# A change to a kernel

A Trainium2 kernel in Tile. Each change is traced through the code before it is run; then its result is given, and at the end why.

## The inputs

The reference program's inputs, by name, type and shape:

~~~text
x: float32 [4, 32, 128, 128]
L0_conv_norm1_w: float32 [1]
L0_conv_norm1_b: float32 [1]
L0_conv_Kcw: float32 [1, 32, 32, 17, 2]
L0_conv_Ksw: float32 [32, 1]
L0_conv_Qcw: float32 [1, 32, 32, 17, 2]
L0_conv_Qsw: float32 [32, 1]
L0_conv_Vcw: float32 [1, 32, 32, 17, 2]
L0_conv_Vsw: float32 [32, 1]
L0_conv_Pcw: float32 [32, 1, 64, 33, 2]
L0_conv_Psw: float32 [1, 32]
L0_conv_attn_w: float32 [1]
L0_conv_attn_b: float32 [1]
L0_conv_norm2_w: float32 [1]
L0_conv_norm2_b: float32 [1]
L0_conv_m0cw: float32 [1, 1, 64, 33, 2]
L0_conv_m0sw: float32 [1, 1]
L0_conv_m1cw: float32 [1, 1, 64, 33, 2]
L0_conv_m1sw: float32 [1, 1]
L0_conv_mon_w: float32 [1]
L0_conv_mon_b: float32 [1]
L1_attn_W1: float32 [256, 16]
L1_attn_b1: float32 [16]
L1_attn_w2: float32 [16, 1]
L1_attn_b2: float32 [1]
L1_ffn_router_w: float32 [128, 8]
L1_ffn_router_b: float32 [8]
L1_ffn_expert_w: float32 [8, 128, 128]
L1_ffn_expert_b: float32 [8, 128]
~~~

## The kernel

This version passes the check below. Parts that the changes do not touch are left out, as marked.

~~~python
import numpy as np
import concourse.bass as bass
import concourse.tile as tile
from concourse import mybir
from concourse.masks import make_identity
F32 = mybir.dt.float32
AF = mybir.ActivationFunctionType
ALU = mybir.AluOpType
AX = mybir.AxisListType
PSUM = bass.MemoryType.PSUM
P = 128
B, T, H, C = 4, 32, 128, 128
NH = 32
KX, KY = 64, 33
KA = 17
GI = 8
NPIX = H * C
A = 16
GROUP_SIZES = (6, 5, 5)
DSCALE = 128.0
NE = 8
IC = 1024
NB = IC // P
QC = 512
QB = QC // P
(N1W, N1B, AW, AB, N2W, N2B, MW, MB, S0, S1, B2) = range(11)
B1, W2, RB = 11, 27, 43
NSMALL = 51
# ... lines 29 to 59 left out
NX = 1 + 3 * KY
NCONST = 192 + 128 + 2 * NX + 32 + 4 + 96 + 64 + P + 32
NM = KX * KY
NK = 13
def _signs():
    groups = []
    a = 0
    for m in GROUP_SIZES:
        s = np.zeros((A + 1, 2**m), np.float32)
        for n in range(2**m):
            for i in range(m):
                s[a + i, n] = -1.0 if n >> i & 1 else 1.0
        groups.append(s)
        a += m
    groups[0][A] = 1.0
    return np.concatenate(groups, 1)
def _inv_std(nc, small, out, var, eps, nhalf):
    n = out.shape[1]
    ve = small.tile([P, n], F32, name="ve", tag=f"ve{n}")
    nc.vector.tensor_scalar(ve, var, eps, None, ALU.add)
    nc.gpsimd.tensor_tensor(out, ve, nhalf.to_broadcast([P, n]), ALU.pow)
def layer0(
    tc, x, kcw, qcw, vcw, pcw, m0cw, m1cw, mcol0, heads, small_row, by_p, inv_cols, dram, x1
):
    nc = tc.nc
    pools = [tc.tile_pool(name="l0_const", bufs=1), tc.tile_pool(name="l0_ps", bufs=2, space=PSUM)]
    pools.append(tc.tile_pool(name="l0_x", bufs=2))
    const, ps, images = (p.__enter__() for p in pools)
    def load(b):
        xt = images.tile([P, T, C], F32, name=f"x_{b}", tag="x")
        for g in range(0, T, GI):
            eng = nc.sync if g % 16 == 0 else nc.scalar
            eng.dma_start(out=xt[:, g : g + GI], in_=x[b, g : g + GI].rearrange("t w c -> w t c"))
        return xt
    loaded = load(0)
    cst = const.tile([P, NCONST], F32, name="cst")
    nc.sync.dma_start(out=cst, in_=by_p)
    icol = const.tile([2 * KY, P], F32, name="icol")
    nc.sync.dma_start(out=icol, in_=inv_cols)
    at = [0]
    def columns(n):
        at[0] += n
        return cst[:, at[0] - n : at[0]]
# ... lines 103 to 107 left out
    par = const.tile([P, NSMALL], F32, name="par")
    nc.sync.dma_start(out=par, in_=small_row.partition_broadcast(P))
    ident = const.tile([P, P], F32, name="ident")
    make_identity(nc, ident)
    mean_w = const.tile([P, P], F32, name="mean_w")
    nc.vector.memset(mean_w, 0.5 / P)
    one_of_8 = const.tile([P, 39], F32, name="one_of_8")
    nc.vector.memset(one_of_8, 0.0)
    nc.vector.memset(one_of_8[:, 7:8], 1.0)
    ones = const.tile([P, P], F32, name="ones")
    nc.vector.memset(ones, 1.0)
    mcw, energy, cross = [], [], []
    for n, src in enumerate((m0cw, m1cw)):
        t = const.tile([P, KY, 2], F32, name=f"mcw{n}_raw")
        m = const.tile([P, 2], F32, name=f"mcol{n}")
# ... lines 123 to 126 left out
        w = const.tile([P, 2, KY], F32, name=f"mcw{n}")
        nc.vector.tensor_copy(w, t.rearrange("p y r -> p r y"))
        mcw.append(w)
        sq = const.tile([P, 2, KY], F32, name=f"msq{n}")
        nc.vector.tensor_mul(sq, w, w)
        en = const.tile([P, KY], F32, name=f"energy{n}")
        nc.vector.tensor_tensor(en, sq[:, 0], sq[:, 1], ALU.add)
        lone = const.tile([P, 1], F32, name=f"lone{n}")
        nc.vector.tensor_scalar(lone, en[:, 0:1], 0.5, None, ALU.mult)
        nc.vector.tensor_scalar(en, en, 2.0, None, ALU.mult)
        h = const.tile([P, 2], F32, name=f"hermitian{n}")
# ... lines 138 to 140 left out
        cr = const.tile([P, KY], F32, name=f"cross{n}")
# ... lines 142 to 151 left out
    w_re = const.tile([P, KA, NH], F32, name="w_re")
    w_im = const.tile([P, KA, NH], F32, name="w_im")
    qk = const.tile([NH, NH], F32, name="qk")
    gb = const.tile([P, 2, 2, NM], F32, name="gb")
    hs = const.tile([NH, 4], F32, name="hs")
    nc.scalar.dma_start(out=hs, in_=heads)
    ks, qs, vs, psw = (hs[:, i : i + 1] for i in range(4))
    pv = const.tile([2 * NH, 1], F32, name="pv")
    nc.scalar.dma_start(out=pv[:NH], in_=heads[:, 2:3])
    nc.scalar.dma_start(out=pv[NH:], in_=heads[:, 2:3])
    psw2 = const.tile([2 * NH, 1], F32, name="psw2")
# ... lines 163 to 165 left out
    with tc.tile_pool(name="l0_prep", bufs=1) as prep:
        def padded(src, name):
            raw = prep.tile([NH, 32, KA, 2], F32, name=f"{name}_raw")
            nc.sync.dma_start(out=raw, in_=src)
            out = []
            for ri in range(2):
                t = prep.tile([NH, KX, KA], F32, name=f"{name}_{ri}")
# ... lines 173 to 175 left out
                c0 = prep.tile([NH, KX], F32, name=f"{name}_c0_{ri}")
# ... lines 177 to 189 left out
        t1 = prep.tile([NH, KX, KA], F32, name="t1")
        t2 = prep.tile([NH, KX, KA], F32, name="t2")
        wd = prep.tile([NH, KA, 2, KX], F32, name="wd")
# ... lines 193 to 197 left out
        ):
# ... lines 199 to 206 left out
            for y0 in range(0, KA, 16):
                n = min(16, KA - y0)
                pt = ps.tile([P, 16, NH], F32, name="pt", tag="a")
# ... lines 210 to 217 left out
        qk1 = prep.tile([NH, 1], F32, name="qk1")
        nc.vector.tensor_scalar(qk1, qs, ks, 128.0, ALU.mult, ALU.mult)
        qkd = prep.tile([NH, NH], F32, name="qkd")
        nc.vector.tensor_scalar(qkd, ident[:NH, :NH], qk1, None, ALU.mult)
        ones_n = prep.tile([NH, NH], F32, name="ones_n")
        nc.vector.memset(ones_n, 1.0)
        pq = ps.tile([NH, NH], F32, name="pq", tag="a")
        nc.tensor.matmul(pq, ones_n, qkd, start=True, stop=True)
        nc.vector.tensor_copy(qk, pq)
        pw = prep.tile([NH, KX, KY, 2], F32, name="pw")
        nc.sync.dma_start(out=pw, in_=pcw)
        p1 = prep.tile([NH, KX, KA], F32, name="p1")
        nc.vector.tensor_scalar(p1, pw[:, :, :KA, 0], psw, None, ALU.add)
        gd = dram.tile([2, NH, NM], F32, name="gd")
        for ri, (b, d, op) in enumerate(
            ((v_re, v_im, ALU.subtract), (v_im, v_re, ALU.add))
        ):
            g = prep.tile([NH, KX, KY], F32, name=f"g{ri}")
# ... lines 236 to 247 left out
    work = [
        tc.tile_pool(name="l0_big", bufs=1),
        tc.tile_pool(name="l0_grp", bufs=2),
        tc.tile_pool(name="l0_small", bufs=1),
# ... lines 252 to 255 left out
    def evacuate(out, in_):
        flip[0] ^= 1
        if flip[0]:
            nc.scalar.copy(out, in_)
        else:
            nc.vector.tensor_copy(out, in_)
    def per_image(name):
        return small.tile([P, T], F32, name=name, tag=name)
    def scalars(op, name, a, b):
        out = per_image(name)
        if isinstance(b, float) or b.shape[1] == 1:
            nc.vector.tensor_scalar(out, a, b, None, op)
        else:
            nc.vector.tensor_tensor(out, a, b, op)
        return out
    def inv_std(name, var, n=T):
        ve, r, t = (one(f"{name}{k}", n) for k in ("_ve", "", "_t"))
        nc.vector.tensor_scalar(ve, var, 1e-5, None, ALU.add)
        nc.scalar.activation(r, ve, AF.Ln)
        nc.scalar.activation(r, r, AF.Exp, scale=-0.5)
        nc.vector.tensor_mul(t, r, r)
        nc.vector.tensor_mul(t, t, ve)
        nc.vector.tensor_scalar(t, t, -0.5, 1.5, ALU.mult, ALU.add)
        nc.vector.tensor_mul(r, r, t)
        return r, ve
    def stats(name, st):
        pk = small.tile([P, 2, T], F32, name="pk", tag="pk")
        sq = small.tile([P, T, 2], F32, name="pk_sq", tag="pk_sq")
        nc.vector.tensor_tensor(pk[:, 0], st[:, :, 1], st[:, :, 4], ALU.add)
        nc.vector.tensor_tensor(pk[:, 1], st[:, :, 2], st[:, :, 5], ALU.add)
        nc.vector.tensor_mul(sq, st[:, :, 1::3], st[:, :, 1::3])
        nc.vector.scalar_tensor_tensor(
            pk[:, 1], pk[:, 1], 1.0 / 64, sq[:, :, 0], ALU.mult, ALU.add
        )
        nc.vector.tensor_tensor(pk[:, 1], pk[:, 1], sq[:, :, 1], ALU.add)
        m = ps.tile([P, 2, T], F32, name="m", tag="wide")
        nc.tensor.matmul(m, mean_w, pk, start=True, stop=True)
        mean, var = per_image(f"{name}_mean"), per_image(f"{name}_var")
        nc.vector.tensor_copy(mean, m[:, 0])
        nc.vector.tensor_mul(var, mean, mean)
        nc.vector.tensor_tensor(var, m[:, 1], var, ALU.subtract)
        return mean, var
    def forward(images, c1, c2, take, change=None):
        n = c1.shape[1]
        z = grp.tile([P, GI, 192], F32, name="z", tag="z")
        for k in range(0, GI, 2):
            pz = ps.tile([P, 2, 192], F32, name="pz", tag="a")
# ... lines 303 to 307 left out
        for k in range(0, GI, 4):
            px = ps.tile([P, 4, n], F32, name="px", tag="b")
# ... lines 310 to 313 left out
    def inverse(spec, take):
        for k in range(0, GI, 4):
            pv2 = ps.tile([2 * KY, 4, P], F32, name="pv2", tag="a")
            for j in range(4):
                nc.tensor.matmul(pv2[:, j], spec[:, k + j], inv, start=True, stop=True)
            v = grp.tile([2 * KY, 4, P], F32, name="v", tag="v", bufs=3)
            evacuate(v, pv2)
            four = ps.tile([P, 4, C], F32, name="four", tag="b")
            for j in range(4):
                nc.tensor.matmul(four[:, j], v[:, j], icol, start=True, stop=True)
            take(k, four)
    def logarithms():
        tc.keep_in_program_order(nc.scalar.preload_act_table_set("natural_log_exp_and_others"))
    logarithms()
    GROUPS = range(0, T, GI)
    def sums(name, matrix, src):
        m = ps.tile(list(src.shape), F32, name=name, tag="wide")
        nc.tensor.matmul(m, matrix, src, start=True, stop=True)
        return m
    def one(name, n=1):
        return small.tile([P, n], F32, name=name, tag=name)
    def image_sums(b, xt):
        rows8 = ps.tile([64, 4, C], F32, name="rows8", tag="wide")
        for g in GROUPS:
            xx2 = grp.tile([P, GI, C], F32, name="xx2", tag="pr", bufs=6)
# ... lines 339 to 349 left out
        ev = grp.tile([64, 4, C], F32, name="ev", tag="v", bufs=3)
        nc.scalar.copy(ev, rows8)
        s12 = ps.tile([P, 2, 512], F32, name="s12", tag="wide")[:, :, :T]
# ... lines 353 to 356 left out
        sv = small.tile([P, 2, T], F32, name="sv", tag="sv")
# ... lines 358 to 366 left out
        gr, _ = inv_std("gn_r", gv, 1)
        gs = one("gs")
        nc.vector.tensor_mul(gs, gm, gr)
        both = small.tile([P, 2, 32], F32, name="both", tag="both")
        nc.vector.tensor_scalar(both[:, 0], of_group, gr, None, ALU.mult)
        nc.vector.tensor_scalar(both[:, 1], of_group, gs, -1.0, ALU.mult, ALU.mult)
        by_group = small.tile([P, 2, 32], F32, name="by_group", tag="by_group")
        nc.vector.tensor_copy(by_group, sums("bg", ones, both))
        n = 1 + 2 * KY
        colg = small.tile([P, 2, n], F32, name="colg", tag="colg")
# ... lines 377 to 388 left out
        y12 = small.tile([P, 2, T], F32, name="y12", tag="y12")
# ... lines 390 to 400 left out
        yr, _ = inv_std("n1_r", yv)
# ... lines 402 to 404 left out
    for b in range(B):
        xt = loaded
# ... lines 407 to 410 left out
        xx = big.tile([P, T, n], F32, name=f"xx_{b}", tag="xx")
        for g in GROUPS:
            def scaled(k, px):
                i = slice(g + k, g + k + 4)
                nc.vector.tensor_tensor(
                    xx[:, i], px, ysc[:, i].unsqueeze(2).to_broadcast([P, 4, n]), ALU.mult
                )
            def less_mean(z):
                nc.vector.tensor_scalar(z[:, :, 0], z[:, :, 0], m128, None, ALU.subtract)
                nc.vector.tensor_scalar(z[:, :, P], z[:, :, P], m128, None, ALU.add)
            forward([xt[:, g + t] for t in range(GI)], colg[:, 0], colg[:, 1], scaled, less_mean)
        def xi_of(yy):
            return xx[:, :, 1 + yy]
        def xf_of(yy):
            return xx[:, :, 1 + KY + yy]
# ... lines 426 to 431 left out
        xd = dram.tile([T, 2, KX, KY], F32, name=f"xd_{b}")
# ... lines 433 to 437 left out
        xm = big.tile([P, 2 * KA, T], F32, name=f"xm_{b}", tag="rs")
        xp = ps.tile([P, KA, T], F32, name="xp", tag="wide")
# ... lines 440 to 446 left out
        so = ps.tile([T, T], F32, name="so", tag="wide")
# ... lines 448 to 452 left out
        sod = grp.tile([T, T, T], F32, name="sod", tag="pr", bufs=6)
# ... lines 454 to 459 left out
        sp = ps.tile([P, T, 16], F32, name="sp", tag="b")
        for yy in range(KA):
            xs_p = xp[:, yy].unsqueeze(2).to_broadcast(tt)
            xs_s = xm[:, yy].unsqueeze(2).to_broadcast(tt)
            pa = grp.tile(tt, F32, name="pa", tag="pr", bufs=6)
            pb = grp.tile(tt, F32, name="pb", tag="pr", bufs=6)
# ... lines 466 to 481 left out
        spt = grp.tile([P, T, 16], F32, name="spt", tag="v", bufs=3)
        nc.scalar.copy(spt, sp)
        nn = [2 * NH, T, 16]
        sc = ps.tile(nn, F32, name="sc", tag="wide")
# ... lines 486 to 500 left out
        ph = grp.tile(nn, F32, name="ph", tag="pr", bufs=6)
        mx = small.tile([2 * NH, 16], F32, name="mx", tag="mx")
# ... lines 503 to 505 left out
        sm = small.tile([2 * NH, 16], F32, name="sm", tag="mx")
# ... lines 507 to 509 left out
        prd = dram.tile([2, T, 16, T], F32, name=f"prd_{b}")
        pr = big.tile([P, 4, 2, T], F32, name=f"pr_{b}", tag="prob")
# ... lines 512 to 525 left out
        for h in range(2):
            r = slice(32 * h, 32 * h + 32)
            cm = ps.tile([P, T, 16], F32, name="cm", tag="a")
            nc.tensor.matmul(cm, pv[r].to_broadcast([NH, P]), ph[r], start=True, stop=True)
            cd = grp.tile([P, T, 16], F32, name="cd", tag="v", bufs=3)
# ... lines 531 to 535 left out
        bd = small.tile([P, 4, T], F32, name="bd", tag="bd")
# ... lines 537 to 542 left out
        q = big.tile([P, T, C], F32, name=f"q_{b}", tag="q")
        def skips(c0):
            px = ps.tile([P, 4, P], F32, name="pxt", tag="a")
            for k in range(4):
                for j in range(4):
                    nc.tensor.matmul(
                        px[32 * j : 32 * j + 32, k],
                        xt[:, :, c0 + 4 * k + j],
                        ident,
                        start=True,
                        stop=True,
                    )
            xq = grp.tile([P, 4, P], F32, name="xq", tag="v", bufs=3)
            for k in range(4):
                g = c0 // 4 + k
                nc.scalar.activation(
# ... lines 559 to 561 left out
                    bias=by_group[:, 1, g : g + 1],
                    scale=by_group[:, 0, g : g + 1],
                )
            sk = ps.tile([P, 16, T], F32, name="sk", tag="b")
# ... lines 566 to 570 left out
        rs = big.tile([P, KX, KY], F32, name=f"rs_{b}", tag="rs")
        at_c = 0
        for x0 in range(0, KX, NK):
            nk = min(NK, KX - x0)
            m = nk * KY
            po = ps.tile([P, NK * KY], F32, name="po", tag="a")[:, :m]
            for i in range(4):
                xb = grp.tile([P, 2, NK * KY], F32, name="xb", tag="xb", bufs=4)[:, :, :m]
# ... lines 579 to 586 left out
                xw = ps.tile([P, 2, 512], F32, name="xw", tag="wide")[:, :, :m]
                for r in range(2):
                    nc.scalar.copy(xw[:, r], xb[:, r])
                for k in range(2):
                    for ri in range(2):
                        u = grp.tile([P, 2, NK * KY], F32, name="u", tag="pr", bufs=6)[:, :, :m]
                        gk = gb[:, k, ri, x0 * KY : x0 * KY + m].unsqueeze(1).to_broadcast([P, 2, m])
                        if (2 * k + ri + 4 * i) % 8 in (1, 4, 6):
                            nc.gpsimd.tensor_tensor(u, xb, gk, ALU.mult)
                        else:
                            nc.vector.tensor_tensor(u, xw, gk, ALU.mult)
                        for r in range(2):
                            j = 2 * ri + r
                            nc.tensor.matmul(
                                po[32 * j : 32 * j + 32],
                                pr[:, i, k],
                                u[:, r],
                                start=i == 0 and k == 0,
                                stop=i == 3 and k == 1,
                            )
                if i % 2 and at_c < C:
                    skips(at_c)
                    at_c += 16
            nc.scalar.copy(rs[:, x0 : x0 + nk].rearrange("p x y -> p (x y)"), po)
        yf = big.tile([P, T, 2, KY], F32, name=f"yf_{b}", tag="spec")
        for y0 in range(0, KY, 8):
            n = min(8, KY - y0)
            py = ps.tile([P, 8, 2, T], F32, name="py", tag="b")
# ... lines 615 to 624 left out
        st = grp.tile([P, T, 6], F32, name="st", tag="st")
        for g in GROUPS:
            def add_p(k, four):
                i = slice(g + k, g + k + 4)
                nc.vector.tensor_tensor(q[:, i], q[:, i], four, ALU.add)
                for t in range(g + k, g + k + 4):
                    nc.vector.bn_stats(st[:, t], q[:, t])
            inverse(yf[:, g : g + GI].rearrange("p t r y -> p t (r y)"), add_p)
        qm, qv = stats("q", st)
        qr, _ = inv_std("q_r", qv)
        ra = scalars(ALU.mult, "ra", qr, par[:, AW : AW + 1])
        va = scalars(ALU.mult, "va", ra, ra)
        nc.vector.tensor_mul(va, va, qv)
        r2, _ = inv_std("r2", va)
        nc.vector.tensor_mul(r2, r2, ra)
        nc.vector.tensor_scalar(r2, r2, par[:, N2W : N2W + 1], None, ALU.mult)
        xr = xt
        def add_attention(g):
            for t in range(g, g + GI):
                nc.vector.scalar_tensor_tensor(
                    xr[:, t], q[:, t], ra[:, t : t + 1], xr[:, t], ALU.mult, ALU.add
                )
        def spectra(layer, src):
            w = mcw[layer]
            spec = big.tile([P, T, 2 * KY], F32, name="spec", tag="spec")
            sq = big.tile([P, T, KY], F32, name="sqx", tag="rs")
            shape = [P, 4, 2, KY]
            def over_modes(ri):
                return w[:, ri].unsqueeze(1).unsqueeze(1).to_broadcast(shape)
            def halves(t):
                return t.rearrange("p t (r y) -> p t r y", r=2)
            for g in GROUPS:
                def weighted(k, px):
                    i = slice(g + k, g + k + 4)
                    part = grp.tile([P, 4, 2 * KY], F32, name="part", tag="part", bufs=3)
                    nc.scalar.activation(sq[:, i], px[:, :, KY : 2 * KY], AF.Square)
                    nc.vector.tensor_tensor(
                        halves(spec[:, i]), halves(px[:, :, KY:]), over_modes(0), ALU.mult
                    )
                    nc.vector.tensor_tensor(
                        halves(part), halves(px[:, :, : 2 * KY]), over_modes(1), ALU.mult
                    )
                    nc.gpsimd.tensor_tensor(spec[:, i], spec[:, i], part, ALU.add)
                forward([src[:, g + t] for t in range(GI)], cols1[:, 1:], cols2[:, 1:], weighted)
            nc.vector.memset(spec[0:1, :, 0], 0.0)
            return spec, sq
        def weighed(name, sq, weights):
            t = big.tile([P, T, KY], F32, name="wsq", tag="xx")
            nc.vector.tensor_tensor(
                t, sq, weights.unsqueeze(1).to_broadcast([P, T, KY]), ALU.mult
            )
            s = per_image(f"{name}_s")
            nc.vector.tensor_reduce(s, t, AX.X, ALU.add)
            m = ps.tile([P, T], F32, name="ms", tag="wide")
            nc.tensor.matmul(m, ones, s, start=True, stop=True)
            out = per_image(name)
            nc.vector.tensor_copy(out, m)
            return out
        spec, sq = spectra(0, q)
        v0 = weighed("v0", sq, energy[0])
# ... lines 685 to 693 left out
        gl = big.tile([P, T, C], F32, name=f"g_{b}", tag="y")
        st = grp.tile([P, T, 6], F32, name="st", tag="st")
        for g in GROUPS:
            def gelu(k, four):
                for j in range(4):
# ... lines 699 to 702 left out
                    nc.scalar.activation(
# ... lines 704 to 706 left out
                        bias=hb[:, t : t + 1],
                        scale=hs0[:, t : t + 1],
                    )
                    nc.vector.bn_stats(st[:, t], gl[:, t])
            inverse(spec[:, g : g + GI], gelu)
            add_attention(g)
        logarithms()
        if b + 1 < B:
            normed = image_sums(b + 1, loaded)
        glm, glv = stats("gl", st)
        spec, sq = spectra(1, gl)
        v1 = weighed("v1", sq, energy[1])
        vc = weighed("vc", sq, cross[1])
        r1, _ = inv_std("r1", v1)
# ... lines 721 to 728 left out
        rm, _ = inv_std("rm", v1)
# ... lines 730 to 737 left out
        for g in GROUPS:
            i = slice(g, g + GI)
            for t in range(g, g + GI):
                nc.scalar.activation(
# ... lines 742 to 744 left out
                    bias=cq[:, t : t + 1],
                    scale=c2[:, t : t + 1],
                )
            nc.gpsimd.tensor_tensor(xr[:, i], xr[:, i], gl[:, i], ALU.add)
            def last(k, four):
                for j in range(4):
                    t = g + k + j
                    nc.vector.scalar_tensor_tensor(
                        xr[:, t], four[:, j], c3[:, t : t + 1], xr[:, t], ALU.mult, ALU.add
                    )
# ... lines 755 to 758 left out
def layer1(tc, x1, w1t_in, signs, vec17, expert_w, expert_b, router_w, small_row, out):
    nc = tc.nc
    nblk = T
    pools = [
        tc.tile_pool(name="l1_const", bufs=1),
        tc.tile_pool(name="l1_keys", bufs=2),
        tc.tile_pool(name="l1_work", bufs=2),
        tc.tile_pool(name="l1_small", bufs=2),
        tc.tile_pool(name="l1_ps", bufs=1, space=PSUM),
    ]
    const, keys, work, small, ps = (p.__enter__() for p in pools)
    tc.keep_in_program_order(nc.scalar.preload_act_table_set("natural_log_exp_and_others"))
    ident = const.tile([P, P], F32, name="ident1")
    make_identity(nc, ident)
    par = const.tile([P, NSMALL], F32, name="par1")
    nc.sync.dma_start(out=par, in_=small_row.partition_broadcast(P))
    nhalf = const.tile([P, 1], F32, name="nhalf1")
    nc.vector.memset(nhalf, -0.5)
    wr = const.tile([P, NE], F32, name="wr")
    nc.sync.dma_start(out=wr, in_=router_w)
    we = const.tile([P, NE, C], F32, name="we")
    nc.scalar.dma_start(out=we, in_=expert_w.rearrange("e d c -> d e c"))
    later = const.tile([P, 2, P], F32, name="later")
    nc.gpsimd.memset(later, 1.0)
    nc.gpsimd.affine_select(
        out=later,
        in_=later,
        compare_op=ALU.is_gt,
        fill=0.0,
# ... lines 788 to 791 left out
    rank = const.tile([P, NE], F32, name="rank")
    for e in range(NE):
        nc.vector.memset(rank[:, e : e + 1], float(NE - e))
    centre = const.tile([P, P + 1], F32, name="centre")
    nc.vector.tensor_scalar(centre[:, :P], ident, 1.0 / C, None, ALU.subtract)
    nc.vector.memset(centre[:, P:], 1.0 / C)
    def misc(name):
        return ps.tile([P, 512], F32, name=name, tag="m")
    mean = const.tile([P, P], F32, name="mean")
    nc.vector.memset(mean, 1.0 / C)
    eb = work.tile([P, NE, C], F32, name="eb", tag="xt", bufs=1)
# ... lines 803 to 806 left out
    for w, row in (
        (wr, par[:, RB : RB + NE]),
        (we[:, :4].rearrange("p e c -> p (e c)"), eb[:, :4].rearrange("p e c -> p (e c)")),
        (we[:, 4:].rearrange("p e c -> p (e c)"), eb[:, 4:].rearrange("p e c -> p (e c)")),
    ):
        n = w.shape[1]
        pm = misc("pm")[:, :n]
        nc.tensor.matmul(pm, mean, w, start=True, stop=True)
        nc.vector.tensor_tensor(w, w, pm, ALU.subtract)
        nc.vector.scalar_tensor_tensor(w, row, 1.0 / C, w, ALU.mult, ALU.add)
    sg = const.tile([A + 1, P], F32, name="sg")
    nc.sync.dma_start(out=sg, in_=signs)
    w1t = const.tile([A, 2, P], F32, name="w1t")
    nc.sync.dma_start(out=w1t, in_=w1t_in)
    v17 = const.tile([A + 1, 2], F32, name="v17")
    nc.sync.dma_start(out=v17, in_=vec17)
    mq, mk = (const.tile([P, P], F32, name=n) for n in ("mq", "mk"))
    for s, dst in ((0, mq), (1, mk)):
        pm = misc("pm")
        nc.tensor.matmul(pm[:, :P], w1t[:, s], sg[:A], start=True, stop=True)
        nc.vector.tensor_copy(dst, pm[:, :P])
    pv = misc("pv")
    nc.tensor.matmul(pv[:, :2], sg, v17, start=True, stop=True)
    sgv = const.tile([P, 2], F32, name="sgv")
    nc.vector.tensor_copy(sgv, pv[:, :2])
    one = const.tile([P, 1], F32, name="one1")
# ... lines 833 to 836 left out
    off = const.tile([P, 2], F32, name="off")
# ... lines 838 to 840 left out
    kmul = const.tile([P, 1], F32, name="kmul")
    nc.vector.tensor_scalar(kmul, sgv[:, 1:2], 1.0 / DSCALE, None, ALU.mult)
    NONE, SOME, KEEPS, KEPT, LATER = range(5)
    gap = (LATER, lambda: None)
    def norm_pieces(src, dst, nb):
        st = small.tile([P, NB, 6], F32, name="st", tag="ln_st", bufs=3)
        mv = small.tile([P, NB, 2], F32, name="mv", tag="ln_mv", bufs=3)
        r = small.tile([P, NB], F32, name="r", tag="ln_r", bufs=3)
        mr = small.tile([P, NB], F32, name="mr", tag="ln_mr", bufs=3)
        def stats(k0):
            for k in range(k0, k0 + 4):
                nc.vector.bn_stats(st[:, k], src[:, k])
        def scale():
            for k in range(nb):
                nc.vector.bn_aggr(mv[:, k], st[:, k])
            v = slice(0, nb)
            nc.gpsimd.tensor_scalar(r[:, v], mv[:, v, 1], 1e-5, None, ALU.add)
            nc.gpsimd.tensor_tensor(r[:, v], r[:, v], nhalf.to_broadcast([P, nb]), ALU.pow)
            nc.gpsimd.tensor_tensor(mr[:, v], mv[:, v, 0], r[:, v], ALU.mult)
            nc.gpsimd.tensor_scalar(mr[:, v], mr[:, v], 1.0, None, ALU.subtract)
        def apply(k0):
            for k in range(k0, k0 + 2):
                nc.gpsimd.tensor_scalar(
                    dst[:, k], src[:, k], r[:, k : k + 1], mr[:, k : k + 1], ALU.mult, ALU.subtract
                )
        pieces = [(NONE, lambda k=k: stats(k)) for k in range(0, nb, 4)] + [(NONE, scale)]
        return pieces + [(NONE, lambda k=k: apply(k)) for k in range(0, nb, 2)]
    def transpose_half(src, xt, h):
        pt = misc("pt")
        for j in range(4):
            nc.tensor.transpose(pt[:, j * P : (j + 1) * P], src[:, 4 * h + j, :], ident)
        nc.vector.tensor_copy(xt[:, h * 512 : (h + 1) * 512], pt)
    def prepare(b, i0, own):
        kx, ke, kf = own
        xc = work.tile([P, NB, C], F32, name="xc", tag="xc", bufs=4)
        nc.sync.dma_start(out=xc, in_=x1[b, i0 : i0 + NB].rearrange("t w c -> w t c"))
        own_kx = kx[:, i0 : i0 + NB]
        xt = work.tile([P, IC], F32, name="xt", tag="xt", bufs=1)
        qe, qf = (work.tile([P, IC], F32, name=n, tag=n, bufs=3) for n in ("qe", "qf"))
        def exchange(dst, src):
            nc.sync.dma_start(out=dst[:64], in_=src[64:])
            nc.sync.dma_start(out=dst[64:], in_=src[:64])
        def as_keys(h):
            i = slice(i0 * P + h * 512, i0 * P + (h + 1) * 512)
            pz = misc("pz")
            nc.tensor.matmul(pz, mk, xt[:, h * 512 : (h + 1) * 512], start=True, stop=True)
            nc.scalar.activation(ke[:, i], pz, AF.Exp, bias=kbias)
            ks = work.tile([P, 512], F32, name="ks", tag="ks", bufs=1)
            nc.gpsimd.tensor_scalar(ks, ke[:, i], kmul, None, ALU.mult)
            exchange(kf[:, i], ks)
        def as_queries(h):
            i = slice(h * 512, (h + 1) * 512)
            pz = misc("pz")
            nc.tensor.matmul(pz, mq, xt[:, i], start=True, stop=True)
            nc.scalar.activation(qe[:, i], pz, AF.Exp, bias=qbias)
            exchange(qf[:, i], qe[:, i])
        pieces = [(NONE, lambda: None)] * 2 + norm_pieces(xc, own_kx, NB)
        pieces += [gap] + [(SOME, lambda h=h: transpose_half(own_kx, xt, h)) for h in range(2)]
        for h in range(2):
            pieces.append((SOME, lambda h=h: as_keys(h)))
            pieces.append((SOME, lambda h=h: as_queries(h)))
        return (qe, qf), pieces
    def finish(b, i0, nb, att):
        fe = [P, nb, NE]
        def over_e(t):
            return t.unsqueeze(2).to_broadcast(fe)
        def stat(tag):
            return small.tile([P, NB], F32, name=tag, tag=tag)[:, :nb]
        xc = work.tile([P, NB, C], F32, name="xc", tag="xc", bufs=4)
        nc.sync.dma_start(out=xc[:, :nb], in_=x1[b, i0 : i0 + nb].rearrange("t w c -> w t c"))
        def attention(k0):
            pa = misc("pa")[:, : 2 * (C + 1)].rearrange("p (k c) -> p k c", c=C + 1)
            for k in range(2):
                q = (k0 + k) % QB * P
                nc.tensor.matmul(
                    pa[:, k], att[(k0 + k) // QB][:, q : q + P], centre, start=True, stop=True
                )
            rden = small.tile([P, 2, 1], F32, name="rden", tag="rden")
            nc.vector.tensor_scalar(rden, pa[:, :, C:], 1e-10, None, ALU.add)
            nc.vector.reciprocal(rden, rden)
            for k in range(2):
                nc.vector.scalar_tensor_tensor(
                    xc[:, k0 + k], pa[:, k, :C], rden[:, k], xc[:, k0 + k], ALU.mult, ALU.add
                )
        x2 = work.tile([P, NB, C], F32, name="x2", tag="x2", bufs=1)
        x2t = work.tile([P, IC], F32, name="x2t", tag="x2t")
        hot1, hot2, wgt = (
            small.tile([P, NB, NE], F32, name=n, tag=n)[:, :nb] for n in ("hot1", "hot2", "wgt")
# ... lines 929 to 931 left out
        def greatest(top, hot):
            pl, v = at["pl"], at["v"]
            nc.vector.tensor_reduce(top, pl, AX.X, ALU.max)
            nc.vector.tensor_tensor(v, pl, over_e(top), ALU.is_equal)
            nc.vector.tensor_tensor(v, v, rank.unsqueeze(1).to_broadcast(fe), ALU.mult)
            nc.vector.tensor_reduce(vm, v, AX.X, ALU.max)
            nc.vector.tensor_tensor(hot, v, over_e(vm), ALU.is_equal)
        def first():
            bank = misc("pl")
            at["pl"], at["v"] = (
                bank[:, i * nb * NE : (i + 1) * nb * NE].rearrange("p (k e) -> p k e", e=NE)
                for i in range(2)
            )
            pl = at["pl"]
            for k in range(nb):
                nc.tensor.matmul(pl[:, k], x2t[:, k * P : (k + 1) * P], wr, start=True, stop=True)
            greatest(top1, hot1)
            nc.vector.scalar_tensor_tensor(pl, hot1, -1e30, pl, ALU.mult, ALU.add)
        def second():
            greatest(top2, hot2)
            nc.gpsimd.tensor_tensor(top2, top2, top1, ALU.subtract)
        def share():
            nc.scalar.activation(top2, top2, AF.Exp)
            nc.scalar.activation(w1, top2, AF.Ln, bias=one)
            nc.scalar.activation(w1, w1, AF.Exp, scale=-1.0)
        def weights():
            nc.gpsimd.tensor_tensor(top2, top2, w1, ALU.mult)
            nc.gpsimd.tensor_tensor(hot1, hot1, over_e(w1), ALU.mult)
            nc.gpsimd.tensor_tensor(hot2, hot2, over_e(top2), ALU.mult)
            nc.gpsimd.tensor_tensor(wgt, hot1, hot2, ALU.add)
        def experts(k, e0):
            px = misc("px").rearrange("p (e c) -> p e c", c=C)
            nc.tensor.matmul(
                px, x2t[:, k * P : (k + 1) * P], we[:, e0 : e0 + 4], start=True, stop=True
            )
            for e in range(4):
                nc.vector.scalar_tensor_tensor(
                    xc[:, k], px[:, e], wgt[:, k, e0 + e : e0 + e + 1], xc[:, k], ALU.mult, ALU.add
                )
            if k == nb - 1 and e0:
                nc.sync.dma_start(
                    out=out[b, i0 : i0 + nb].rearrange("t w c -> w t c"), in_=xc[:, :nb]
                )
        pieces = [(NONE, lambda: None)] * 2
        pieces += [(SOME, lambda k=k: attention(k)) for k in range(0, nb, 2)]
        pieces += norm_pieces(xc, x2, nb)
        pieces += [gap] + [(SOME, lambda h=h: transpose_half(x2, x2t, h)) for h in range(nb // 4)]
        pieces += [(KEEPS, first), (KEPT, second), gap, (NONE, share), gap, (NONE, weights), gap]
        pieces += [
            (SOME, lambda k=k, e=e: experts(k, e)) for k in range(nb) for e in range(0, NE, 4)
        ]
        return pieces
    chunks = [(b, i0) for b in range(B) for i0 in range(0, nblk, NB)]
    units = []
    for c, (b, i0) in enumerate(chunks):
        for h in range(2):
            j0 = i0 + h * QB
            for jb in range(j0 + 1):
                units.append((c, h, 0, False, ((jb, 0, 0, QC),)))
            units.append((c, h, 2 * P, False, ((j0 + 2, 2 * P, 2 * P, QC),)))
            units.append((c, h, 0, True, ((j0 + 1, P, P, QC), (j0 + 3, 3 * P, 0, P))))
    state = {}
    sums = {}
    live = {}
    def begin(c):
        b, i0 = chunks[c]
        if i0 == 0:
            own = (keys.tile([P, nblk, C], F32, name=f"kx_{b}", tag="kx"),) + tuple(
                keys.tile([P, nblk * P], F32, name=f"{n}_{b}", tag=n) for n in ("ke", "kf")
            )
        else:
            own = state[c - 1][0]
        qs, pieces = prepare(b, i0, own)
        state[c] = (own, qs)
        return pieces
    def operands(u, part):
        c, h, _, _, parts = units[u]
        k, q = state[c][0][1 + part], state[c][1][part]
        for g, r0, n in ((0, 0, 64), (1, 64, 32), (2, 96, 32)):
            r0 = (r0 + 64 * part) % P
            for n_part, (jb, q0, c0, c1) in enumerate(parts):
                j = slice(jb * P, (jb + 1) * P)
                i = h * QC + q0
                yield g, n_part, c0, c1, k[r0 : r0 + n, j], q[r0 : r0 + n, i : i + c1 - c0]
    def products(u):
        todo = []
        if u < len(units):
            d = ps.tile([P, 3, 512], F32, name="d", tag="d")
            live[u, "d"] = d
            todo += [(d[:, g, c0:c1], g, p, k, q) for g, p, c0, c1, k, q in operands(u, 0)]
        if 0 <= u - 1 < len(units):
            n = ps.tile([P, 1, 512], F32, name="n0", tag="n0"), ps.tile(
                [P, 2, 512], F32, name="n1", tag="n1"
            )
            live[u - 1, "n"] = n
            dst = (n[0][:, 0], n[1][:, 0], n[1][:, 1])
            todo += [
                (dst[g][:, c0:c1], g, p, k, q) for g, p, c0, c1, k, q in operands(u - 1, 1)
            ]
        for o, _, _, k, q in sorted(todo, key=lambda t: (t[1] > 0, t[2])):
            nc.tensor.matmul(o, k, q, start=True, stop=True)
    def attend(u):
        c, h, _, is_last, parts = units[u]
        kx = state[c][0][0]
        if parts[0][0] == 0:
            sums[c, h] = ps.tile([P, 512], F32, name="po", tag="o")
        po = sums[c, h]
        e = live.pop((u, "e"))
        for jb, q0, c0, c1 in parts:
            nc.tensor.matmul(
                po[:, q0 : q0 + c1 - c0],
                kx[:, jb],
                e[:, c0:c1],
                start=jb == 0,
                stop=is_last and q0 > 2 * P,
                skip_group_check=True,
            )
        if is_last:
            att = work.tile([P, QC], F32, name="att", tag="att", bufs=6)
            nc.vector.tensor_copy(att, po)
            sums[c, h] = att
    first_unit = [min(u for u, v in enumerate(units) if v[0] == c) for c in range(len(chunks))]
    starts = [
        (max(0, first_unit[max(0, c - 2)] + 4) if c > 1 else 0, c, first_unit[c] - 1)
        for c in range(1, len(chunks))
    ]
    for _, piece in begin(0):
        piece()
    todo, end, ended, ending, keeper = [], 0, [], [], []
    with tc.manual_schedule():
        for u in range(len(units) + 4):
            products(u)
            if u < len(units):
                lo = units[u][2]
                r = work.tile([P, 3, QC], F32, name="r", tag="r", bufs=3)
                live[u, "r"] = r
                d = live.pop((u, "d"))
                nc.scalar.activation(r[:, :, lo:], d[:, :, lo:], AF.Ln, scale=1.0 / DSCALE)
            if 0 <= u - 1 < len(units):
                v = u - 1
                lo = units[v][2]
                r, n = live.pop((v, "r")), live.pop((v, "n"))
                for g, part in ((slice(0, 1), n[0]), (slice(1, 3), n[1])):
                    nc.vector.tensor_tensor(r[:, g, lo:], part[:, :, lo:], r[:, g, lo:], ALU.mult)
                e = work.tile([P, QC], F32, name="e", tag="e", bufs=5)
                live[v, "e"] = e
                nc.gpsimd.tensor_tensor(e[:, lo:], r[:, 0, lo:], r[:, 1, lo:], ALU.add)
                nc.gpsimd.tensor_tensor(e[:, lo:], e[:, lo:], r[:, 2, lo:], ALU.add)
            if u < len(units):
                lo = units[u][2]
                r = live[u, "r"]
                nc.scalar.activation(r[:, :, lo:], r[:, :, lo:], AF.Exp, scale=-1.0)
            if 0 <= u - 2 < len(units):
                c, h, lo, _, parts = units[u - 2]
                e = live[u - 2, "e"]
                nc.scalar.activation(e[:, lo:], e[:, lo:], AF.Exp)
                if parts[0][0] >= chunks[c][1] + h * QB:
                    own = e[:, lo : lo + len(parts) * P].rearrange("p (k c) -> p k c", c=P)
                    nc.gpsimd.tensor_tensor(own, own, later[:, : len(parts)], ALU.mult)
            if 0 <= u - 4 < len(units):
                attend(u - 4)
                c, h, _, is_last, _ = units[u - 4]
                if is_last and c == len(chunks) - 1:
                    b, i0 = chunks[c]
                    ending.append((b, i0 + h * QB, QB, [sums[c, h]]))
                elif is_last and h == 1:
                    ending.append((*chunks[c], NB, [sums[c, h] for h in range(2)]))
            if starts and u >= starts[0][0] and not todo:
                _, c, end = starts.pop(0)
                todo = begin(c)
            if ending and (not ended or len(ended) == 1 and len(ended[0]) <= 2 * NB):
                ended.append(finish(*ending.pop(0)))
            need = -(-len(todo) // max(1, end - u))
            pe, left = False, 2
            queues = sorted(ended, key=lambda p: len(p) <= 2 * NB)
            queues.insert(0 if len(todo) + 4 > end - u else 2, todo)
            for pieces in queues:
                n = max(need, 1) if pieces is todo else 2
                while pieces and n and (left or pieces is todo):
                    kind = pieces[0][0]
                    if kind == LATER:
                        pieces.pop(0)
                        break
                    if kind and (pe or n < 2 and pieces is not todo) and (need < 2 or pieces is not todo):
                        break
                    if kind in (SOME, KEEPS) and keeper and keeper[0] is not pieces:
                        break
                    pe = pe or kind > 0
                    if kind in (KEEPS, KEPT):
                        keeper = [pieces] if kind == KEEPS else []
                    pieces.pop(0)[1]()
                    n, left = n - 1, left - 1
            ended = [p for p in ended if p]
        while ended or ending:
            if ending and (not ended or len(ended) == 1 and len(ended[0]) <= 2 * NB):
                ended.append(finish(*ending.pop(0)))
            for pieces in ended:
                pieces.pop(0)[1]()
                while pieces and pieces[0][0] == KEPT:
                    pieces.pop(0)[1]()
            ended = [p for p in ended if p]
    for p in reversed(pools):
        p.__exit__(None, None, None)
def kernel(**inputs):
# ... lines 1136 to 1170 left out
    arrays = {f"in_{k}": np.ascontiguousarray(v) for k, v in arrays.items()}
    nc = bacc.Bacc("TRN2", target_bir_lowering=False, num_devices=1)
    t = {
        k[3:]: nc.dram_tensor(k, v.shape, mybir.dt.from_np(v.dtype), kind="ExternalInput").ap()
        for k, v in arrays.items()
    }
    out = nc.dram_tensor("out", (B, T, H, C), F32, kind="ExternalOutput").ap()
    with tile.TileContext(nc) as tc, tc.tile_pool(
        name="dram", bufs=1, space=bass.MemoryType.DRAM
    ) as dram:
        x1 = dram.tile([B, T, H, C], F32, name="x1")
# ... lines 1182 to 1194 left out
    r = run_bass_kernel_spmd(nc, [arrays], core_ids=[0])
    return r.results[0]["out"]
~~~

## The check

Each version is built for the chip and then run in the instruction-level simulator with its race detector on. The run must end, and the outputs must be finite and agree with the reference within bounds. A version can fail by a data race, a semaphore race, a deadlock, NaN or inf, wrong values, a read of memory that it has not written, or a refusal by the build. The simulator fills memory that was never written with NaN and refuses most reads of bytes that still belong to an earlier tile. Tile gives a tile its slot at its first write; tiles of one tag take their slots in the order in which the code first writes them, while other ready work may be reordered; a deadlock over slots is found when the kernel is built. The race detector takes semaphore waits and drains, with what follows from them, as order. Queue order serves between TensorE's matmuls and transposes, except in the row-tile case below; on another engine it does not order a compute instruction's write after an earlier compute instruction's read, whatever the distance. It also counts as data races, when nothing orders them, two engines on one PSUM bank and 32-partition quadrant, reads included; two matmuls from different row tiles of one tiling mode into one bank and quadrant; and two Pool instructions in which different Q7 cores both read or both write the same 16 partitions, the cores being counted from each operand's start partition. A wait on an engine's compute instruction covers its earlier compute instructions. Most reads of SBUF or PSUM bytes last written under another tensor's name are refused, padding included.

## Change 1, to the kernel above

~~~diff
--- before.py
+++ after.py
@@ -841,36 +841,42 @@
     kmul = const.tile([P, 1], F32, name="kmul")
     nc.vector.tensor_scalar(kmul, sgv[:, 1:2], 1.0 / DSCALE, None, ALU.mult)
     NONE, SOME, KEEPS, KEPT, LATER = range(5)
-    gap = (LATER, lambda: None)
-    def norm_pieces(src, dst, nb):
+    gap = (LATER, 0.0, 0.0, lambda: None)
+    def norm_pieces(src, dst, nb, beside=True):
         st = small.tile([P, NB, 6], F32, name="st", tag="ln_st", bufs=3)
         mv = small.tile([P, NB, 2], F32, name="mv", tag="ln_mv", bufs=3)
         r = small.tile([P, NB], F32, name="r", tag="ln_r", bufs=3)
         mr = small.tile([P, NB], F32, name="mr", tag="ln_mr", bufs=3)
+        engine = nc.gpsimd if beside else nc.vector
         def stats(k0):
+            for k in range(k0, k0 + 2):
+                nc.vector.bn_stats(st[:, k], src[:, k])
+        def aggregate(k0):
             for k in range(k0, k0 + 4):
-                nc.vector.bn_stats(st[:, k], src[:, k])
+                nc.vector.bn_aggr(mv[:, k], st[:, k])
         def scale():
-            for k in range(nb):
-                nc.vector.bn_aggr(mv[:, k], st[:, k])
             v = slice(0, nb)
-            nc.gpsimd.tensor_scalar(r[:, v], mv[:, v, 1], 1e-5, None, ALU.add)
+            engine.tensor_scalar(r[:, v], mv[:, v, 1], 1e-5, None, ALU.add)
             nc.gpsimd.tensor_tensor(r[:, v], r[:, v], nhalf.to_broadcast([P, nb]), ALU.pow)
-            nc.gpsimd.tensor_tensor(mr[:, v], mv[:, v, 0], r[:, v], ALU.mult)
-            nc.gpsimd.tensor_scalar(mr[:, v], mr[:, v], 1.0, None, ALU.subtract)
+            engine.tensor_tensor(mr[:, v], mv[:, v, 0], r[:, v], ALU.mult)
+            engine.tensor_scalar(mr[:, v], mr[:, v], 1.0, None, ALU.subtract)
         def apply(k0):
             for k in range(k0, k0 + 2):
-                nc.gpsimd.tensor_scalar(
+                engine.tensor_scalar(
                     dst[:, k], src[:, k], r[:, k : k + 1], mr[:, k : k + 1], ALU.mult, ALU.subtract
                 )
-        pieces = [(NONE, lambda k=k: stats(k)) for k in range(0, nb, 4)] + [(NONE, scale)]
-        return pieces + [(NONE, lambda k=k: apply(k)) for k in range(0, nb, 2)]
+        sums = [(NONE, 0.6, 0.0, lambda k=k: stats(k)) for k in range(0, nb, 2)]
+        after = [(NONE, 0.6, 0.0, lambda k=k: aggregate(k)) for k in range(0, nb, 4)]
+        after += [gap, (NONE, 0.0, 2.3, scale), gap]
+        for k in range(0, nb, 2):
+            after += [(NONE, 0.0, 1.6, lambda k=k: apply(k)), gap]
+        return sums, after
     def transpose_half(src, xt, h):
         pt = misc("pt")
         for j in range(4):
             nc.tensor.transpose(pt[:, j * P : (j + 1) * P], src[:, 4 * h + j, :], ident)
         nc.vector.tensor_copy(xt[:, h * 512 : (h + 1) * 512], pt)
-    def prepare(b, i0, own):
+    def prepare(b, i0, own, beside):
         kx, ke, kf = own
         xc = work.tile([P, NB, C], F32, name="xc", tag="xc", bufs=4)
         nc.sync.dma_start(out=xc, in_=x1[b, i0 : i0 + NB].rearrange("t w c -> w t c"))
@@ -894,12 +900,13 @@
             nc.tensor.matmul(pz, mq, xt[:, i], start=True, stop=True)
             nc.scalar.activation(qe[:, i], pz, AF.Exp, bias=qbias)
             exchange(qf[:, i], qe[:, i])
-        pieces = [(NONE, lambda: None)] * 2 + norm_pieces(xc, own_kx, NB)
-        pieces += [gap] + [(SOME, lambda h=h: transpose_half(own_kx, xt, h)) for h in range(2)]
+        load = [(NONE, 0.0, 0.0, lambda: None), gap] * 2
+        sums, after = norm_pieces(xc, own_kx, NB, beside)
+        pieces = [(SOME, 0.7, 0.0, lambda h=h: transpose_half(own_kx, xt, h)) for h in range(2)]
         for h in range(2):
-            pieces.append((SOME, lambda h=h: as_keys(h)))
-            pieces.append((SOME, lambda h=h: as_queries(h)))
-        return (qe, qf), pieces
+            pieces.append((SOME, 0.0, 1.6, lambda h=h: as_keys(h)))
+            pieces.append((SOME, 0.0, 0.0, lambda h=h: as_queries(h)))
+        return (qe, qf), load + sums + after, pieces
     def finish(b, i0, nb, att):
         fe = [P, nb, NE]
         def over_e(t):
@@ -972,13 +979,20 @@
                 nc.sync.dma_start(
                     out=out[b, i0 : i0 + nb].rearrange("t w c -> w t c"), in_=xc[:, :nb]
                 )
-        pieces = [(NONE, lambda: None)] * 2
-        pieces += [(SOME, lambda k=k: attention(k)) for k in range(0, nb, 2)]
-        pieces += norm_pieces(xc, x2, nb)
-        pieces += [gap] + [(SOME, lambda h=h: transpose_half(x2, x2t, h)) for h in range(nb // 4)]
-        pieces += [(KEEPS, first), (KEPT, second), gap, (NONE, share), gap, (NONE, weights), gap]
+        pieces = [(NONE, 0.0, 0.0, lambda: None), gap] * 2
+        sums, after = norm_pieces(xc, x2, nb)
+        for k in range(0, nb, 2):
+            pieces += [(SOME, 1.1, 0.0, lambda k=k: attention(k)), sums[k // 2]]
+        pieces += after
         pieces += [
-            (SOME, lambda k=k, e=e: experts(k, e)) for k in range(nb) for e in range(0, NE, 4)
+            (SOME, 0.7, 0.0, lambda h=h: transpose_half(x2, x2t, h)) for h in range(nb // 4)
+        ]
+        pieces += [(KEEPS, 1.4, 0.0, first), (KEPT, 1.2, 0.2, second), gap]
+        pieces += [(NONE, 0.0, 0.0, share), gap, (NONE, 0.0, 1.1, weights), gap]
+        pieces += [
+            (SOME, 1.4, 0.0, lambda k=k, e=e: experts(k, e))
+            for k in range(nb)
+            for e in range(0, NE, 4)
         ]
         return pieces
     chunks = [(b, i0) for b in range(B) for i0 in range(0, nblk, NB)]
@@ -993,7 +1007,7 @@
     state = {}
     sums = {}
     live = {}
-    def begin(c):
+    def begin(c, beside=True):
         b, i0 = chunks[c]
         if i0 == 0:
             own = (keys.tile([P, nblk, C], F32, name=f"kx_{b}", tag="kx"),) + tuple(
@@ -1001,9 +1015,9 @@
             )
         else:
             own = state[c - 1][0]
-        qs, pieces = prepare(b, i0, own)
+        qs, norm, pieces = prepare(b, i0, own, beside)
         state[c] = (own, qs)
-        return pieces
+        return norm, pieces
     def operands(u, part):
         c, h, _, _, parts = units[u]
         k, q = state[c][0][1 + part], state[c][1][part]
@@ -1055,9 +1069,12 @@
         (max(0, first_unit[max(0, c - 2)] + 4) if c > 1 else 0, c, first_unit[c] - 1)
         for c in range(1, len(chunks))
     ]
-    for _, piece in begin(0):
-        piece()
-    todo, end, ended, ending, keeper = [], 0, [], [], []
+    norm, pieces = begin(0, beside=False)
+    norm_1, todo = begin(1, beside=False)
+    for piece in norm + pieces + norm_1:
+        piece[-1]()
+    starts.pop(0)
+    end, ended, ending, keeper = first_unit[1] - 1, [], [], []
     with tc.manual_schedule():
         for u in range(len(units) + 4):
             products(u)
@@ -1098,37 +1115,36 @@
                     ending.append((*chunks[c], NB, [sums[c, h] for h in range(2)]))
             if starts and u >= starts[0][0] and not todo:
                 _, c, end = starts.pop(0)
-                todo = begin(c)
+                todo = sum(begin(c), [])
             if ending and (not ended or len(ended) == 1 and len(ended[0]) <= 2 * NB):
                 ended.append(finish(*ending.pop(0)))
-            need = -(-len(todo) // max(1, end - u))
-            pe, left = False, 2
+            hurry = sum(p[0] in (SOME, LATER) for p in todo) + 6 > end - u
             queues = sorted(ended, key=lambda p: len(p) <= 2 * NB)
-            queues.insert(0 if len(todo) + 4 > end - u else 2, todo)
+            queues.insert(0 if hurry else 2, todo)
+            pe, dve, pool = False, 0.0, 0.0
             for pieces in queues:
-                n = max(need, 1) if pieces is todo else 2
-                while pieces and n and (left or pieces is todo):
-                    kind = pieces[0][0]
+                while pieces:
+                    kind, t_dve, t_pool, piece = pieces[0]
                     if kind == LATER:
                         pieces.pop(0)
                         break
-                    if kind and (pe or n < 2 and pieces is not todo) and (need < 2 or pieces is not todo):
+                    if kind and pe or dve + t_dve > 1.8 or pool and pool + t_pool > 1.7:
                         break
                     if kind in (SOME, KEEPS) and keeper and keeper[0] is not pieces:
                         break
-                    pe = pe or kind > 0
+                    pe, dve, pool = pe or kind > 0, dve + t_dve, pool + t_pool
                     if kind in (KEEPS, KEPT):
                         keeper = [pieces] if kind == KEEPS else []
-                    pieces.pop(0)[1]()
-                    n, left = n - 1, left - 1
+                    pieces.pop(0)
+                    piece()
             ended = [p for p in ended if p]
         while ended or ending:
             if ending and (not ended or len(ended) == 1 and len(ended[0]) <= 2 * NB):
                 ended.append(finish(*ending.pop(0)))
             for pieces in ended:
-                pieces.pop(0)[1]()
+                pieces.pop(0)[-1]()
                 while pieces and pieces[0][0] == KEPT:
-                    pieces.pop(0)[1]()
+                    pieces.pop(0)[-1]()
             ended = [p for p in ended if p]
     for p in reversed(pools):
         p.__exit__(None, None, None)
~~~

### Trace

**Step 1. Inventory, in diff order.**
- `gap` and every piece become `(kind, t_dve, t_pool, fn)`.
- `norm_pieces` gains `beside`, which selects Pool or Vector. Stats go in twos, aggregates in fours, and it returns `sums, after`. Tags ln_st, ln_mv, ln_r, ln_mr (bufs=3) are unchanged.
- `prepare` returns `load + sums + after` and `pieces` separately. Tags xc, xt, qe, qf are unchanged.
- `finish` interleaves `attention` with `sums[k // 2]`.
- `begin` passes `beside` and returns two lists.
- The prologue runs chunk 0 whole and the norm of chunk 1 on Vector, then `starts.pop(0)`.
- The picker uses `hurry`, `dve`, `pool` and `pe` in place of `need` and `left`. The drain loop takes `[-1]`.
- No tile, tag or PSUM bank is added.

**Step 2. Names and tuple shapes.** Does a local `sums` hide the dictionary used by `attend`? It is assigned only inside `norm_pieces`, `prepare` and `finish`, so it is local there; layer1's `sums = {}` is untouched. `sum(begin(c), [])` joins two lists. Every consumer unpacks four fields or takes `[-1]`. For nb=8, `sums` has four entries and `k // 2` runs 0..3; for nb=4, two entries and 0..1. Aggregates cover 0..3 and 4..7, or 0..3. The names close.

**Step 3. Vector operands.** With `beside=False`, Vector takes `tensor_scalar(r, mv[:, v, 1], 1e-5, ...)`, a `tensor_tensor` of mv and r, and the apply with two [P,1] F32 scalars. The Trainium skill's VectorE page allows two such scalars if they share a dtype, and they do. All tiles start at partition 0, so the quadrant warning does not apply. `ALU.pow` stays on Pool. The r and mr crossings between engines are ordinary tile dependencies that get semaphores. The arithmetic is unchanged.

**Step 4. Prologue.** `begin(1)` precedes chunk 0's pieces: does it need something not yet set? It reads `state[c - 1][0]`, which `begin(0)` stored. Its xc load is the second of four xc slots. Its xt (bufs=1, shared with `eb`) receives no slot at `tile()`; its first write is `transpose_half` in `todo`, after chunk 0's xt is read by `as_queries`. `norm_1` fills st, then mv, r and mr, then kx columns 8..15, before the transposes that read them. Closed.

**Step 5. Are keys and queries ready in time?** The old `need` forced completion by `end`; the new picker has only budgets. Chunk lengths within one b are 3+7=10, 11+15=26, 19+23=42 and 27+31=58, so `first_unit` is 0, 10, 36, 78, 136, 146, 172, 214, 272.

Chunk 1: six SOME pieces at u=0. `6 + 6 > 9 - 0` gives hurry, and `pe` admits one per unit, so they end at u=5. `products(10)` is the first reader. Safe.

A full `todo` has 8 LATER and 6 SOME, count 14. With todo first, budgets start at zero. The Pool test `pool and ...` lets even 2.3 through alone. Units: 2 loads, 1 for three stats (0.6 three times is not above 1.8), 1 for the last stat and two aggregates, 1 scale, 4 applies, 6 SOME: 15 units, count+1.

Hurry begins once `count + 6 > end - u`. From its first unit at the boundary, count+6 units remain through u=end, and the reader is `products(end + 1)`. Count falls by at most one per unit, so hurry persists.

**Step 6. Can the keeper hold todo longer than that slack?** SOME is refused while another list is keeper. While todo leads with SOME it takes `pe`, so KEEPS cannot start. KEEPS can start during a NONE phase; KEPT may then be refused behind scale or apply (1.6+0.2 exceeds 1.7), but todo still advances. When todo reaches SOME it breaks with zero budgets and KEPT (1.2) runs that unit: one unit lost. The other finish list cannot outrank it: for nb=8, KEPT's list is longer than 16 and sorts first. Need is count+2 against count+6. Closed by the `+ 6`.

Late starts: chunk 2 begins at u=6 with end 35, distance 29. Chunk 6 begins between 140 and 146 with end 171, at least 25. Both exceed 19, so the whole window is available. Chunk 3 has end 77, chunk 5 has 145, chunk 7 has 213; each starts much earlier.

**Step 7. Slots under the new pace.** qe/qf, bufs=3: chunk c's write needs chunk c-3 done, last read at `products(first_unit[c-2])`; starts lie at `first_unit[c-2] + 4`. Chunk 1 needs only the second slot. Keys, bufs=2: b=2 starts at 176 or later; b=0 is last attended at 139. Closed.

xc, bufs=4: two finishes plus one preparation. ln tags, bufs=3: the same three owners. x2, bufs=1: a second finish starts at `len <= 2 * NB`; for nb=8 the last sixteen pieces are experts, so x2's transposes are already issued. x2t and the hot/weight tiles have two owners at most.

**Step 8. att, bufs=6.** Finishes are asked for at u=139, 149, 175, 217, 275. One alone needs about 18 units before its experts and 16 for them. The tight place is 139 to 175: chunk 4's finish waits for chunk 3's to shorten, roughly 157 to 165 with chunk 6's preparation competing. Chunks 3 and 4 hold four att tiles; chunk 3's are read by about 145. Chunk 5 adds its two by 175, chunk 6's first comes at 194. Six are not exceeded; no program-order cycle.

**Step 9. Tag "m", bufs=1, and the drain loop.** Between `first` and `second`, pl holds the bank; SOME and KEEPS of other lists are refused. Could the main loop end between them, where the drain ignores `keeper`? Chunk 14's finish is asked for at 489 but starts at 498, and its experts run from 524. The nb=4 half starts at 524 with 32 pieces: loads 524-525, attention 526-527, aggregate 528, scale 529, apply 530-531. At 16 pieces it ties with the older list, which is stable-sorted first and ends at 543. Transpose 544, first 545, second 546, experts in the drain loop. At 547 the last half starts with `keeper` empty. The drain runs KEPT right after KEEPS. Closed.

**Step 10. Data order.** `sums[k // 2]` follows the `attention(k)` that updates xc k and k+1; aggregate, scale and apply follow in list order. The left-out lines of `finish` are not needed here. Splitting pieces creates no untracked access.

**Step 11. Forecast.** No fault was found. The riskiest new access is `products(first_unit[c])` reading qe and ke now that `need` is gone; `hurry = ... + 6 > end - u`, todo placed first and zero initial budgets close it with about four units to spare. The residual risk is a slot cycle in a crowded stretch. The version is expected to pass.

Verdict before the run: it passes the check (chance of passing: 91 in 100).

### Result

The version passed the check. It also gave the right result on a Trainium2 chip.

## Why change 1 passed

A near version read memory that it had not written, or went out of bounds:

~~~text
RuntimeError: Attempt to read data for sbuf tensor qe_16725 (id: 1884) accessed memory that's potentially conflicting with
  - qe_13260 (line 885, 
~~~

From that version to this one (the hunks that bear on the fault; 3 others are left out):

~~~diff
--- before.py
+++ after.py
@@ -1129,5 +1119,5 @@
             if ending and (not ended or len(ended) == 1 and len(ended[0]) <= 2 * NB):
                 ended.append(finish(*ending.pop(0)))
-            hurry = sum(p[0] in (SOME, LATER) for p in todo) + 2 > end - u
+            hurry = sum(p[0] in (SOME, LATER) for p in todo) + 6 > end - u
             queues = sorted(ended, key=lambda p: len(p) <= 2 * NB)
             queues.insert(0 if hurry else 2, todo)
~~~

The easiest place to break is the query write against `products(first_unit[c])`, now that `need` is gone. A full `todo` holds 8 LATER and 6 SOME entries and takes 15 units; `as_queries(0)` comes in the thirteenth.

The tight case is a batch's second chunk. Chunks 4 and 5 begin at units 136 and 146, and chunk 5 is begun only after chunk 4's `todo` is empty. If chunk 4's list is left whole until `hurry`, `+ 6` gives 20 units through u=135. Chunk 4 then ends at 130, or 131 with one keeper stall, and chunk 5 gets 15 or 14 units through u=145. With `+ 2`, chunk 4 ends at 134 or 135, leaving 11 or 10: too few for `as_queries(0)`.

The near version's message shows a read of one `qe` tile whose bytes still conflict with an earlier `qe`. That fits a product issued before its query write. Of the printed lines, only `hurry` differs, and it decides when queries are issued; the three hunks left out cannot be judged here. That it was such a batch-second chunk, and not another, is likely; the message does not name the chunk.

The deciding rules come from the code (`not todo`, program order of pieces) and from the check, which refuses bytes of an earlier tile.

The trace in hindsight. Step 5, with its `hurry` count, decided it. Its "chunk 5 has 145 ... each starts much earlier" is not supported: the printed bounds let chunk 5 begin as late as 131 or 132, which is 14 or 13 before 145, under its own threshold of 19. Step 11's "about four units to spare" holds for a chunk starting with a full window; in the chunk 4 to 5 chain, `as_queries(0)` has two units spare, or one after a keeper stall. Step 6's "Need is count+2 against count+6" overlooks that chain: by that count `+ 2` would also suffice, yet the near version failed. The pass settles that the slots and budgets held in that schedule.

To carry over. When a work picker's deadline guard changes, check the hand-over from one work list to the next where two deadlines lie close together, here the first two chunks of a batch, and not each list from a full window.
